# A change to a kernel

A Trainium2 kernel in raw Bass. Each change is traced through the code before it is run; then its result is given, and at the end why.

## The inputs

From the reference program:

~~~python
kernel_name = 'mk_seq_postln_d1_jaxref_r8_83fcb6'
~~~

The reference program's inputs, by name, type and shape:

~~~text
L0_attn_X: float32 [1, 2048, 256]
L0_attn_Wq: float32 [256, 256]
L0_attn_bq: float32 [256]
L0_attn_Wk: float32 [256, 256]
L0_attn_bk: float32 [256]
L0_attn_Wv: float32 [256, 256]
L0_attn_bv: float32 [256]
L0_attn_Wo: float32 [256, 256]
L0_attn_bo: float32 [256]
L0_ffn_w_gate: int8 [256, 1024]
L0_ffn_w_up: int8 [256, 1024]
L0_ffn_w_down: int8 [1024, 256]
L0_ffn_s_gate: float32 [1024]
L0_ffn_s_up: float32 [1024]
L0_ffn_s_down: float32 [256]
~~~

## The kernel

This version passes the check below. Parts that the changes do not touch are left out, as marked.

~~~python
import math
import numpy as np
import concourse.bass as bass
from concourse import mybir
from contextlib import ExitStack
def layer_program(nc, X, Wq, bq, Wk, bk, Wv, bv, Wo, bo, w_gate, w_up, w_down, s_gate, s_up, s_down, out):
    f32, f32r, bf16 = mybir.dt.float32, mybir.dt.float32r, mybir.dt.bfloat16
    i8, i32 = mybir.dt.int8, mybir.dt.int32
    ALU = mybir.AluOpType
    ACT = mybir.ActivationFunctionType
    AXX = mybir.AxisListType.X
    MAX_ACROSS = bass.bass_isa.ReduceOp.max
    P = 128
    S, HID = X.shape[1], X.shape[2]
    NH = 16
    HD = HID // NH
    INTER = s_gate.shape[0]
    KO = HID // P
    TT = S // P
    CW = 512
    CH = S // CW
    TPC = TT // CH
    MT = INTER // P
    HPB = P // HD
    NQ = 4
    QUADS = NH // NQ
    STEPS = CH * QUADS
    UPS = TT
    UW = CW // HD
    SHIFT_ROWS = 2
    PROD = 1 + SHIFT_ROWS
    ROWS = PROD + 3 * HD
    HALF = 64
    VW = HD + 1
    NSLOT = 2
    HALVES = 6
    SCALE = float(HD) ** -0.5
    SAFE = 40.0
    EPS = 1e-5
    POLY = [0.4982859140894164613, 0.35375531691484622205, 0.10783493581371737526, 0.038644725022105762576,
            -0.0003985434765180381617, 0.0018775767000199889862]
    MONIC = [p / POLY[5] for p in POLY[:5]]
    EXP_FACTOR = 2.0 / POLY[5]
    TO_BITS = SCALE * math.log2(math.e) * 2 ** 23
    LOWEST = -126.0 * 2 ** 23
    FRACTION, ONE, EXPONENT, BIAS = 0x007FFFFF, 0x3F800000, 0x7F800000, 0x40000000
    with ExitStack() as ctx:
        arena_at = (nc.sbuf_base + 63) // 64 * 64
        place_at = [arena_at]
        def place(name, shape, dt, at=None):
            size = int(np.prod(shape[1:])) * {f32: 4, f32r: 4, i32: 4, bf16: 2, i8: 1}[dt]
            where = place_at[0] if at is None else at
            if at is None:
                place_at[0] += (size + 63) // 64 * 64
            return nc.alloc_sbuf_tensor_at(name, shape, dt, offset=where)
        def region(size):
            at = place_at[0]
            place_at[0] += size
            return at
        KB = 1024
# ... lines 61 to 71 left out
        sdown_b = place("sdown_b", [P, HID], f32)
# ... lines 73 to 85 left out
        stats = place("stats", [P, TT, 6], f32)
        mean_var = place("mean_var", [P, TT, 2], f32)
        var_eps = place("var_eps", [P, TPC], f32)
        rstd = place("rstd", [P, TT], f32)
        neg_mean = place("neg_mean", [P, TT], f32)
        warm = place("warm", [P, TPC], f32)
        log_factor = place("log_factor", [P, 1], f32)
        minus_half = place("minus_half", [P, TPC], f32)
# ... lines 94 to 96 left out
        x_by = x_tok[:].rearrange("p (j c) n -> p j c n", c=CH)
        at_parts = region(32 * KB)
        k_part = [place(f"k_part{i}", [P, 2, S], f32r, at_parts + 16 * KB * i) for i in range(KO)]
        wd = place("wd", [P, MT, HID], f32r, at_parts + 16 * KB)
        r_tmp = place("r_tmp", [P, TPC, HID], f32, at_parts + 24 * KB)
        out_tmp = place("out_tmp", [P, TPC, HID], f32, at_parts + 28 * KB)
# ... lines 103 to 115 left out
        h_hi = place("h_hi", [P, MT, CW], f32r, at + 16 * KB)
        h_lo = place("h_lo", [P, MT, CW], f32r, at + 32 * KB)
# ... lines 118 to 127 left out
        at_dram = nc.dram_tensor("at_dram", [CH, HD, NH, VW, UW], f32).ap()
        ps = ctx.enter_context(nc.psum_tensor("ps", [P, 8, CW], f32))
        ACC = 6
        def sem(name):
            return ctx.enter_context(nc.semaphore(name))
# ... lines 133 to 190 left out
        ln1_sum = sem("ln1_sum")
# ... lines 192 to 197 left out
        yt_ready = sem("yt_ready")
        gate_up_psum = sem("gate_up_psum")
        gate_up_free = sem("gate_up_free")
        silu_done = sem("silu_done")
        h_hi_ready = sem("h_hi_ready")
        h_ready = sem("h_ready")
        down_psum = sem("down_psum")
        down_free = sem("down_free")
        ln2_sum = sem("ln2_sum")
        ln2_stat = sem("ln2_stat")
        ln2_gate = sem("ln2_gate")
        ln2_aggr = sem("ln2_aggr")
        ln2_var = sem("ln2_var")
        ln2_rstd = sem("ln2_rstd")
        ln2_ready = sem("ln2_ready")
        tail_sum = sem("tail_sum")
        tail_mean = sem("tail_mean")
        tail_scaled = sem("tail_scaled")
        stored = sem("stored")
        block = ctx.enter_context(nc.Block())
        x_view = X.rearrange("a (j d c u) n -> (a j) d u c n", d=CH, c=CH, u=UW)
        out_view = out.rearrange("a (j d c u) n -> (a c) d u j n", d=CH, c=CH, u=UW)
        FFN_BANK = 7
        SCALE_AT, WO_AT, TURN_AT = 7, 10, 13
        LAST = CH - 1
        QK = [(c, k) for c in range(CH) for k in (0, 2, 1, 3)]
        NQK = len(QK)
        QK_BANKS = 4
        X_BANK = 6
        WARM_BANK, WARM_BEFORE, WARM_BEHIND = 5, 24, 8
        V_BANK = [4, 5, 2, 3, 4, 5, 7, 6]
        NORM_BANK = [6, 7, 0, 1]
        LAST_SQUARES = NQK - 4
        QUERY = 16 * 2 * NQ
        SHIFT = 16 * NQ
        def loaded(s):
            return QUERY + (s // 2) * (QUERY + SHIFT)
        def keys_of(quad):
            return 16 * 2 * NQ * 2 if quad == 0 else 16 * (2 * NQ + 2)
        def poly_tiles(s):
            if s < 2:
                return []
            if s > QUADS and s % QUADS == 1:
                return [10]
            if s > QUADS and s % QUADS == 2:
                return [4, 10]
            return [2, 7, 12]
        def value_order(s):
            behind = {2: 6, 4: 8, 7: 11, 10: 15, 12: 15}
            late = {behind[kt]: kt for kt in poly_tiles(s)}
            others = [kt for kt in range(UPS) if kt not in poly_tiles(s)]
            return [late[i] if i in late else others.pop(0) for i in range(UPS)]
        ORDER = [value_order(s) for s in range(STEPS)]
        BY_POLY = [2 * (UPS * s + kt) for s in range(STEPS) for kt in poly_tiles(s)]
        POLY_NO = {g: n for n, g in enumerate(BY_POLY)}
        BY_ACT = [g for g in range(2 * UPS * STEPS) if g not in POLY_NO]
        ACT_NO = {g: n for n, g in enumerate(BY_ACT)}
        def products_of(g):
            s, kt = g // 2 // UPS, g // 2 % UPS
            return UPS * s + (kt if g % 2 else ORDER[s].index(kt)) + 1
        def part_of(c, k, part):
            if k < 2:
                return qy[:, c, k, part, :]
            return k_part[k - 2][:, part, c * CW:(c + 1) * CW]
        @block.sync
        def _(sp):
            def load_weight(i, w):
                sp.dma_start(w_raw[:, i, :].rearrange("p (k n) -> p k n", k=KO),
                             w.rearrange("(k p) n -> p k n", p=P)).then_inc(w_loaded[i], 16)
            def load_x(j):
                for d in range(CH):
                    sp.dma_start(x_tok[UW * d:UW * (d + 1), TPC * j:TPC * (j + 1), :], x_view[j, d]
                                 ).then_inc(x_loaded[j], 16)
# ... lines 271 to 313 left out
            def load_queries(s, slot, done):
                for hh in range(NQ):
                    load_q(s, slot, hh, done)
            def load_shift(s, slot, done):
                for hh in range(NQ):
                    at, row = HALF * (hh % 2) + 1, NQ * s + hh
                    sp.dma_start(q_slot[slot].bitcast(f32)[at:at + SHIFT_ROWS, hh // 2, :],
                                 shift.bitcast(f32)[row:row + 1, :, :]).then_inc(done, 16)
            def move_out(s):
                c = s // QUADS
                for hh in range(NQ):
                    sp.dma_start(at_dram[c, :, NQ * (s % QUADS) + hh, :, :].rearrange("r d u -> d r u"),
                                 attn_q[s % 2][32 * hh:32 * hh + VW, :, :]).then_inc(at_put[s % 2], 16)
            def move_in(c):
                for i in range(2):
                    sp.wait_ge(at_put[i], 16 * NQ * (QUADS // 2) * (c + 1))
                if c:
                    sp.wait_ge(wo_psum, 2 * c)
                for ko in range(KO):
                    sp.dma_start(at32[:, ko, :, :], at_dram[c, HPB * ko:HPB * (ko + 1), :, :, :]
                                 .rearrange("r h d u -> (r h) d u")).then_inc(at_moved, 16)
# ... lines 335 to 374 left out
                if s % QUADS == QUADS - 1:
                    move_in(s // QUADS)
            for c in range(LAST):
                sp.wait_ge(ln2_ready, c + 1)
                for d in range(CH):
                    sp.dma_start(out_view[c, d], out_tmp[UW * d:UW * (d + 1), :, :]).then_inc(stored, 16)
            for b in range(2):
                sp.wait_ge(ln2_ready, LAST + b + 1)
                sp.wait_ge(tail_scaled, b + 1)
                for d in range(2):
                    sp.dma_start(out_view[LAST, d, :, 2 * b:2 * b + 2, :], out_tmp[UW * d:UW * (d + 1), 2 * b:2 * b + 2, :]
                                 ).then_inc(stored, 16)
            sp.wait_ge(stored, 16 * CH * (LAST + 2))
        @block.gpsimd
        def _(pool):
            steps = [0]
            def then(instruction):
                steps[0] += 1
                instruction.then_inc(pool_step, 1)
                pool.wait_ge(pool_step, steps[0])
            then(nc.gpsimd.memset(ident[:], 0.0))
            nc.gpsimd.affine_select(out=ident[:], in_=ident[:], compare_op=ALU.not_equal, fill=1.0, base=0,
                                    pattern=[[-1, P]], channel_multiplier=1).then_inc(consts_ready, 1)
            then(nc.gpsimd.memset(head_sum[:], 1.0))
            then(nc.gpsimd.affine_select(out=head_sum[:], in_=head_sum[:], compare_op=ALU.is_ge, fill=0.0, base=0,
                                         pattern=[[-HD, 32]], channel_multiplier=1))
            nc.gpsimd.affine_select(out=head_sum[:], in_=head_sum[:], compare_op=ALU.is_ge, fill=0.0, base=HD - 1,
                                    pattern=[[HD, 32]], channel_multiplier=-1).then_inc(consts_ready, 1)
            nc.gpsimd.memset(minus_half[:], -0.5).then_inc(warm_ready, 1)
            pool.wait_ge(warm_ready, 1)
            for half in range(2):
                nc.gpsimd.memset(k_stack[0].bitcast(f32)[HALF * half:HALF * half + PROD, :, :], 1.0
                                 ).then_inc(ones_ready, 1)
                pool.wait_ge(ones_ready, half + 1)
            pool.wait_ge(w_ready, 3)
            nc.gpsimd.memset(v_all[:, :, :, HD:VW], 1.0).then_inc(v_ones, 1)
            for n in range(LAST_SQUARES):
                c, k = QK[n]
                part = part_of(c, k, 0).bitcast(f32)
                pool.wait_ge(hi_ready, n + 1)
                nc.gpsimd.tensor_tensor(squares[:, k, c * CW:(c + 1) * CW], part, part, ALU.mult
                                        ).then_inc(squares_pool, 1)
            pool.wait_ge(norms_ready, 3)
            nc.gpsimd.partition_all_reduce(norm_all[:], norm_qk[:], P, MAX_ACROSS).then_inc(norms_reduced, 1)
            pool.wait_ge(bo_loaded, 16)
            pool.wait_ge(xt_ready, 2 * CH)
            for t in range(0, TT, 2):
                nc.gpsimd.tensor_tensor(x_tok[:, t:t + 2, :], x_tok[:, t:t + 2, :],
                                        bo_b[:].unsqueeze(1).to_broadcast([P, 2, HID]), ALU.add
                                        ).then_inc(bo_added, 1)
            def ln1_power(c):
                pool.wait_ge(ln1_var, c + 1)
                nc.gpsimd.tensor_tensor(rstd[:, TPC * c:TPC * (c + 1)], var_eps[:], minus_half[:], ALU.pow
                                        ).then_inc(ln1_rstd, 1)
            pool.wait_ge(late_loaded, 16 * 3)
            for c in range(LAST):
                ln1_power(c)
            pool.wait_ge(scores_ready, 2 * UPS * (STEPS - QUADS + 1))
            nc.gpsimd.tensor_copy(wg[:], gate8[:].bitcast(i8)).then_inc(ffn_w_ready, 1)
            nc.gpsimd.tensor_copy(wu[:], up8[:].bitcast(i8)).then_inc(ffn_w_ready, 1)
            pool.wait_ge(poly_done, len(BY_POLY))
            nc.gpsimd.tensor_copy(wd[:], down8[:].bitcast(i8)).then_inc(ffn_w_ready, 1)
            ln1_power(LAST)
            for c in range(LAST):
                pool.wait_ge(ln2_var, c + 1)
                nc.gpsimd.tensor_tensor(rstd[:, 0:TPC], var_eps[:], minus_half[:], ALU.pow).then_inc(ln2_rstd, 1)
            pool.wait_ge(down_free, 2 * LAST + 1)
            nc.gpsimd.tensor_tensor(r_tmp[:, 0:2, :], r_tmp[:, 0:2, :], x_by[:, 0:2, LAST, :], ALU.add
                                    ).then_inc(tail_sum, 1)
            for b in range(2):
                pool.wait_ge(ln2_var, LAST + b + 1)
                nc.gpsimd.tensor_tensor(rstd[:, 2 * b:2 * b + 2], var_eps[:, 2 * b:2 * b + 2],
                                        minus_half[:, 0:2], ALU.pow).then_inc(ln2_rstd, 1)
        @block.scalar
        def _(act):
            act.dma_start(w_raw[:, 0, :].rearrange("p (k n) -> p k n", k=KO),
                          Wq.rearrange("(k p) n -> p k n", p=P)).then_inc(w_loaded[0], 16)
            for d in range(2, CH):
                act.dma_start(x_tok[UW * d:UW * (d + 1), 0:TPC, :], x_view[0, d]).then_inc(x_loaded[0], 16)
            act.dma_start(bq_c[:], bq.rearrange("(k p) -> p k", p=P),
                          allow_slow_non_contiguous=True).then_inc(bias_loaded, 16)
            act.dma_start(bk_c[:], bk.rearrange("(k p) -> p k", p=P),
                          allow_slow_non_contiguous=True).then_inc(bias_loaded, 16)
            act.wait_ge(warm_ready, 1)
            nc.scalar.activation(warm[:], minus_half[:], ACT.Exp).then_inc(warm_ready, 1)
            def hi_of_w(i):
                act.wait_ge(w_loaded[i], 16)
                nc.scalar.copy(w_hi[:, i, :, :], w_raw[:, i, :].rearrange("p (k n) -> p k n", k=KO)
                               ).then_inc(w_hi_ready, 1)
            def hi_of_x(c):
                for ko in range(KO):
                    t = KO * c + ko
                    act.wait_ge(xt_psum, t + 1)
                    nc.scalar.copy(xt_hi[:, ko, c * CW:(c + 1) * CW], ps[:, X_BANK + ko, :]
                                   ).then_inc(xt_hi_ready, 1)
# ... lines 470 to 473 left out
            for n, (c, k) in enumerate(QK):
                b_c = bq_c if k < 2 else bk_c
                if n == 0:
                    act.wait_ge(bias_loaded, 16 * 2)
                act.wait_ge(proj_psum, n + 1)
                nc.scalar.activation(part_of(c, k, 0), ps[:, n % QK_BANKS, :], ACT.Identity,
                                     bias=b_c[:, k % 2:k % 2 + 1]).then_inc(hi_ready, 1)
                if n >= LAST_SQUARES:
                    act.wait_ge(hi_ready, n + 1)
                    nc.scalar.activation(squares[:, k, c * CW:(c + 1) * CW], part_of(c, k, 0).bitcast(f32), ACT.Square
                                         ).then_inc(squares_act, 1)
                if n % 4 == 1 and c + 1 < CH:
                    hi_of_x(c + 1)
            act.wait_ge(v_psum, TT // 2)
            act.wait_ge(factor_ready, 1)
            waited = 0
            for n, g in enumerate(BY_ACT):
                ring = g % 3
                act.wait_ge(scores_ready, g + 1)
                if n >= HALVES and products_of(BY_ACT[n - HALVES]) > waited:
                    waited = products_of(BY_ACT[n - HALVES])
                    act.wait_ge(pv_done, waited)
                nc.scalar.activation(
                    probs[:, n % HALVES, :, :].rearrange("p a b -> p (a b)"),
                    ps[:, 2 * ring:2 * ring + 2, :].rearrange("p a b -> p (a b)"),
                    ACT.Exp, bias=log_factor[:], scale=SCALE).then_inc(exp_done, 1)
            act.wait_ge(warm_ready, 2)
            nc.scalar.activation(warm[:], minus_half[:], ACT.Silu)
            act.wait_ge(scales_loaded, 16 * 3)
            def h_high(u):
                act.wait_ge(gate_up_free, u + 1)
                nc.scalar.copy(h_hi[:, u % MT, :], h32[:, u % 2, :]).then_inc(h_hi_ready, 1)
            for u in range(CH * MT):
                act.wait_ge(gate_up_psum, u + 1)
                if u >= 2:
                    act.wait_ge(gate_up_free, u - 1)
                nc.scalar.activation(sg[:, u % 2, :], ps[:, u % 2, :], ACT.Silu, scale=sgate_c[:, u % MT:u % MT + 1]
                                     ).then_inc(silu_done, 1)
                if u % MT:
                    h_high(u - 1)
                if u % MT == MT - 1:
                    h_high(u)
            act.wait_ge(stored, 16 * CH * LAST)
            for b in range(2):
                i = 2 * b
                act.wait_ge(tail_mean, b + 1)
                nc.scalar.activation(out_tmp[:, i, :], r_tmp[:, i, :], ACT.Identity, scale=rstd[:, i:i + 1],
                                     bias=neg_mean[:, i:i + 1]).then_inc(tail_scaled, 1)
                act.wait_ge(ln2_ready, LAST + b + 1)
                act.wait_ge(tail_scaled, b + 1)
                for d in range(2, CH):
                    act.dma_start(out_view[LAST, d, :, i:i + 2, :], out_tmp[UW * d:UW * (d + 1), i:i + 2, :]
                                  ).then_inc(stored, 16)
        @block.vector
        def _(dve):
            steps = [0]
            def then(instruction):
                steps[0] += 1
                instruction.then_inc(dve_step, 1)
                dve.wait_ge(dve_step, steps[0])
# ... lines 534 to 539 left out
            def lo_of_w(i):
                dve.wait_ge(w_hi_ready, i + 1)
                nc.vector.tensor_tensor(w_lo[:, i, :, :], w_raw[:, i, :].rearrange("p (k n) -> p k n", k=KO),
                                        w_hi[:, i, :, :].bitcast(f32), ALU.subtract).then_inc(w_ready, 1)
            def lo_of_x(c):
                for ko in range(KO):
                    dve.wait_ge(xt_hi_ready, KO * c + ko + 1)
                    nc.vector.tensor_tensor(xt_lo[:, ko, c * CW:(c + 1) * CW], ps[:, X_BANK + ko, :],
                                            xt_hi[:, ko, c * CW:(c + 1) * CW].bitcast(f32), ALU.subtract
                                            ).then_inc(xt_ready, 1)
# ... lines 550 to 567 left out
            def save_v(p):
                dve.wait_ge(v_psum, p + 1)
                nc.vector.tensor_tensor(
                    v_all[:, 2 * p:2 * p + 2, :, 0:HD],
                    ps[:, V_BANK[p], :].rearrange("p (t h d) -> p t h d", t=2, d=HD),
                    bv_b[:].rearrange("p (h d) -> p h d", d=HD).unsqueeze(1).to_broadcast([P, 2, NH, HD]),
                    ALU.add).then_inc(v_ready, 1)
# ... lines 575 to 582 left out
            def write_bound(slot):
                for half in range(2):
                    row = q_slot[slot][HALF * half:HALF * half + 1, :, :]
                    nc.vector.tensor_scalar(row, row.bitcast(f32), bound_neg[HALF * half:HALF * half + 1, 0:1], None,
                                            ALU.add).then_inc(bound_ready, 1)
# ... lines 588 to 595 left out
            with dve.If(need_exact > 0):
# ... lines 597 to 608 left out
                turned = ps[0:HALF, 0, :]
                nc.vector.tensor_scalar(shift[:, 0, :], turned, -1.0, None, ALU.mult).then_inc(gen_split, 1)
                dve.wait_ge(gen_split, 1)
                nc.vector.scalar_tensor_tensor(shift_rest[:], turned, -1.0, shift[:, 0, :].bitcast(f32), ALU.mult,
                                               ALU.subtract).then_inc(gen_split, 1)
                dve.wait_ge(gen_split, 2)
                nc.vector.tensor_copy(shift[:, 1, :], shift_rest[:]).then_inc(gen_split, 1)
            def save_attn(s):
                dve.wait_ge(pv_done, UPS * (s + 1))
                if s >= 2:
                    dve.wait_ge(at_put[s % 2], 16 * NQ * (s // 2))
                nc.vector.tensor_copy(attn_q[s % 2][:], ps[:, ACC, :].rearrange("p (u r) -> p r u", r=HD)
                                      ).then_inc(attn_saved, 1)
            def scale_attn(c):
                dve.wait_ge(at_moved, 16 * KO * (c + 1))
                nc.vector.reciprocal(den[:], at32[:, :, HD, :]).then_inc(den_ready, 1)
                dve.wait_ge(den_ready, c + 1)
                nc.vector.tensor_tensor(at32[:, :, 0:HD, :], at32[:, :, 0:HD, :],
                                        den[:].unsqueeze(2).to_broadcast([P, KO, HD, UW]), ALU.mult
                                        ).then_inc(attn_scaled, 1)
            def ln1_add(c, b):
                bank = FFN_BANK if c < LAST else 6 + b
                dve.wait_ge(wo_psum, 2 * c + b + 1)
                nc.vector.tensor_tensor(x_by[:, 2 * b:2 * b + 2, c, :], x_by[:, 2 * b:2 * b + 2, c, :],
                                        ps[:, bank, :].rearrange("p (a b) -> p a b", a=2), ALU.add
                                        ).then_inc(ln1_sum, 1)
            def ln1_stats(c):
                for j in range(TPC):
                    dve.wait_ge(ln1_sum, 2 * c + j // 2 + 1)
                    last = nc.vector.bn_stats(stats[:, TPC * c + j, :], x_by[:, j, c, :])
                then(last)
                for t in range(TPC * c, TPC * (c + 1)):
                    last = nc.vector.bn_aggr(mean_var[:, t, :], stats[:, t, :])
                then(last)
                if c:
                    dve.wait_ge(ln1_rstd, c)
                nc.vector.tensor_scalar(var_eps[:], mean_var[:, TPC * c:TPC * (c + 1), 1], EPS, None, ALU.add
                                        ).then_inc(ln1_var, 1)
            def ln1_scale(c):
                dve.wait_ge(ln1_rstd, c + 1)
                for j in range(TPC):
                    t = TPC * c + j
                    nc.vector.tensor_scalar(x_by[:, j, c, :], x_by[:, j, c, :], mean_var[:, t, 0:1], rstd[:, t:t + 1],
                                            ALU.subtract, ALU.mult).then_inc(ln1_ready, 1)
            def ln1_parts(c, ko):
                bank = FFN_BANK if c < LAST else 6 + ko
                dve.wait_ge(yt_psum, KO * c + ko + 1)
                nc.vector.tensor_copy(qy[:, c, ko, 0, :], ps[:, bank, :]).then_inc(yt_hi_ready, 1)
                dve.wait_ge(yt_hi_ready, KO * c + ko + 1)
                nc.vector.tensor_tensor(qy[:, c, ko, 1, :], ps[:, bank, :], qy[:, c, ko, 0, :].bitcast(f32), ALU.subtract
                                        ).then_inc(yt_ready, 1)
            def exponentials(n):
                g = BY_POLY[n]
# ... lines 662 to 707 left out
                        ln1_parts(c, 1)
            save_attn(STEPS - 1)
            dve.wait_ge(scales_loaded, 16 * 3)
            def ln2_step(c, step):
                if step == 0:
                    for b in range(2):
                        dve.wait_ge(down_psum, c * TPC + 2 * b + 2)
                        nc.vector.tensor_tensor(r_tmp[:, 2 * b:2 * b + 2, :], ps[:, 4 + 2 * b:6 + 2 * b, 0:HID],
                                                sdown_b[:].unsqueeze(1).to_broadcast([P, 2, HID]), ALU.mult
                                                ).then_inc(down_free, 1)
                elif step == 1:
                    dve.wait_ge(down_free, 2 * c + 2)
                    nc.vector.tensor_tensor(r_tmp[:], r_tmp[:], x_by[:, :, c, :], ALU.add).then_inc(ln2_sum, 1)
                elif step == 2:
                    dve.wait_ge(ln2_sum, c + 1)
                    for i in range(TPC):
                        last = nc.vector.bn_stats(stats[:, i, :], r_tmp[:, i, :])
                    last.then_inc(ln2_stat, 1)
                elif step == 3:
                    dve.wait_ge(ln2_stat, c + 1)
                    for i in range(TPC):
                        last = nc.vector.bn_aggr(mean_var[:, i, :], stats[:, i, :])
                    last.then_inc(ln2_aggr, 1)
                    dve.wait_ge(ln2_aggr, c + 1)
                    nc.vector.tensor_scalar(var_eps[:], mean_var[:, 0:TPC, 1], EPS, None, ALU.add
                                            ).then_inc(ln2_var, 1)
                else:
                    dve.wait_ge(ln2_rstd, c + 1)
                    if c:
                        dve.wait_ge(stored, 16 * CH * c)
                    for i in range(TPC):
                        last = nc.vector.tensor_scalar(out_tmp[:, i, :], r_tmp[:, i, :], mean_var[:, i, 0:1],
                                                       rstd[:, i:i + 1], ALU.subtract, ALU.mult)
                    last.then_inc(ln2_ready, 1)
            def h_low(u):
                dve.wait_ge(h_hi_ready, u + 1)
                nc.vector.tensor_tensor(h_lo[:, u % MT, :], h32[:, u % 2, :], h_hi[:, u % MT, :].bitcast(f32),
                                        ALU.subtract).then_inc(h_ready, 1)
            for c in range(CH):
                for m in range(MT):
                    u = c * MT + m
                    if c and m < 5:
                        ln2_step(c - 1, m)
                    dve.wait_ge(silu_done, u + 1)
                    if u >= 2:
                        dve.wait_ge(h_ready, u - 1)
                    nc.vector.scalar_tensor_tensor(h32[:, u % 2, :], ps[:, 2 + u % 2, :], sup_c[:, m:m + 1],
                                                   sg[:, u % 2, :], ALU.mult, ALU.mult).then_inc(gate_up_free, 1)
                    if m:
                        h_low(u - 1)
                    if m == MT - 1:
                        h_low(u)
                    if u == SCALE_AT:
                        scale_attn(LAST)
                    if u == WO_AT - 1:
                        ln1_add(LAST, 0)
                        ln1_add(LAST, 1)
                        ln1_stats(LAST)
                    if u == WO_AT:
                        ln1_scale(LAST)
                    if u == TURN_AT - 1:
                        ln1_parts(LAST, 0)
                        ln1_parts(LAST, 1)
            def tail_scale_down(b):
                dve.wait_ge(down_psum, LAST * TPC + 2 * b + 2)
                nc.vector.tensor_tensor(r_tmp[:, 2 * b:2 * b + 2, :], ps[:, 4 + 2 * b:6 + 2 * b, 0:HID],
                                        sdown_b[:].unsqueeze(1).to_broadcast([P, 2, HID]), ALU.mult
                                        ).then_inc(down_free, 1)
            def tail_stats(b):
                for i in range(2 * b, 2 * b + 2):
                    last = nc.vector.bn_stats(stats[:, i, :], r_tmp[:, i, :])
                last.then_inc(ln2_stat, 1)
                dve.wait_ge(ln2_stat, LAST + b + 1)
                for i in range(2 * b, 2 * b + 2):
                    last = nc.vector.bn_aggr(mean_var[:, i, :], stats[:, i, :])
                last.then_inc(ln2_aggr, 1)
                dve.wait_ge(ln2_aggr, LAST + b + 1)
                nc.vector.tensor_scalar(var_eps[:, 2 * b:2 * b + 2], mean_var[:, 2 * b:2 * b + 2, 1], EPS, None,
                                        ALU.add).then_inc(ln2_var, 1)
            tail_scale_down(0)
            tail_scale_down(1)
            dve.wait_ge(down_free, 2 * CH)
            nc.vector.tensor_tensor(r_tmp[:, 2:4, :], r_tmp[:, 2:4, :], x_by[:, 2:4, LAST, :], ALU.add
                                    ).then_inc(ln2_sum, 1)
            dve.wait_ge(tail_sum, 1)
            tail_stats(0)
            dve.wait_ge(ln2_sum, CH)
            tail_stats(1)
            dve.wait_ge(stored, 16 * CH * LAST)
            for b in range(2):
                i = 2 * b
                dve.wait_ge(ln2_rstd, LAST + b + 1)
                nc.vector.scalar_tensor_tensor(neg_mean[:, i:i + 1], mean_var[:, i, 0:1], -1.0, rstd[:, i:i + 1],
                                               ALU.mult, ALU.mult).then_inc(tail_mean, 1)
                nc.vector.tensor_scalar(out_tmp[:, i + 1, :], r_tmp[:, i + 1, :], mean_var[:, i + 1, 0:1],
                                        rstd[:, i + 1:i + 2], ALU.subtract, ALU.mult).then_inc(ln2_ready, 1)
        @block.tensor
        def _(pe):
            def keep_busy(count):
                for _ in range(count):
                    nc.tensor.transpose(ps[:, WARM_BANK, 0:P], ident[:], ident[:])
# ... lines 809 to 821 left out
            keep_busy(WARM_BEHIND)
            def products(dst, hi_w, lo_w, hi_x, lo_x, first=False):
                terms = [(w, x, ko) for w, x in ((hi_w, hi_x), (hi_w, lo_x), (lo_w, hi_x)) for ko in range(KO)]
                for n, (w, x, ko) in enumerate(terms):
# ... lines 826 to 955 left out
                                            prob, start=(kt == 0), stop=(kt == TT - 1))
                last.then_inc(pv_done, 1)
            def project_out(c, b):
                bank = FFN_BANK if c < LAST else 6 + b
                if b == 0:
                    pe.wait_ge(attn_scaled, c + 1)
                if c == 0 and b == 0:
                    pe.wait_ge(w_loaded[3], 16)
                if b == 0 and c == LAST:
                    pe.wait_ge(down_free, 2)
                if b == 0 and c:
                    pe.wait_ge(yt_ready, KO * c)
                if b == 1 and c < LAST:
                    pe.wait_ge(ln1_sum, 2 * c + 1)
                for half in range(2):
                    j = 2 * b + half
                    for ko in range(KO):
                        last = nc.tensor.matmul(ps[:, bank, half * HID:(half + 1) * HID],
                                                at32[:, ko, CH * j:CH * (j + 1), :].rearrange("p d u -> p (d u)"),
                                                wo[:, ko, :], start=(ko == 0), stop=(ko == KO - 1))
                last.then_inc(wo_psum, 1)
            def turn_y(c, ko):
                bank = FFN_BANK if c < LAST else 6 + ko
                if ko == 0:
                    pe.wait_ge(ln1_ready, TPC * (c + 1))
                elif c < LAST:
                    pe.wait_ge(yt_ready, KO * c + 1)
                for j in range(TPC):
                    last = nc.tensor.transpose(ps[:, bank, j * P:(j + 1) * P], x_by[:, j, c, ko * P:(ko + 1) * P],
                                               ident[:])
                last.then_inc(yt_psum, 1)
            UNITS = UPS * STEPS
# ... lines 988 to 1001 left out
            def down(u):
                c, m = u // MT, u % MT
                pe.wait_ge(h_ready, u + 1)
                if u == 0:
                    pe.wait_ge(ffn_w_ready, 3)
                    pe.wait_ge(attn_saved, STEPS)
                if m == 0 and c == 1:
                    pe.wait_ge(yt_ready, KO * CH)
                if m == 0 and c >= 2:
                    pe.wait_ge(down_free, 2 * c)
                for i in range(TPC):
                    for j, h in enumerate((h_hi, h_lo)):
                        last = nc.tensor.matmul(ps[:, 4 + i, 0:HID], h[:, m, i * P:(i + 1) * P], wd[:, m, :],
                                                start=(m == 0 and j == 0), stop=(m == MT - 1 and j == 1))
                    if m == MT - 1:
                        last.then_inc(down_psum, 1)
            for u in range(CH * MT):
                c, m = u // MT, u % MT
                if u == WO_AT:
                    project_out(LAST, 0)
                    project_out(LAST, 1)
                if u == TURN_AT:
                    turn_y(LAST, 0)
                    turn_y(LAST, 1)
                if m == 0 and c < LAST:
                    pe.wait_ge(yt_ready, KO * (c + 1))
                if u >= 2:
                    pe.wait_ge(gate_up_free, u - 1)
                for w, bank in ((wg, u % 2), (wu, 2 + u % 2)):
                    for ko in range(KO):
                        for part in range(2):
                            last = nc.tensor.matmul(ps[:, bank, :], w[:, ko, m * P:(m + 1) * P], qy[:, c, ko, part, :],
                                                    start=(ko == 0 and part == 0), stop=(ko == KO - 1 and part == 1))
                last.then_inc(gate_up_psum, 1)
                if m == MT - 1:
                    for b in range(c * MT, (c + 1) * MT):
                        down(b)
_INS = ['L0_attn_X', 'L0_attn_Wq', 'L0_attn_bq', 'L0_attn_Wk', 'L0_attn_bk', 'L0_attn_Wv', 'L0_attn_bv', 'L0_attn_Wo',
        'L0_attn_bo', 'L0_ffn_w_gate', 'L0_ffn_w_up', 'L0_ffn_w_down', 'L0_ffn_s_gate', 'L0_ffn_s_up', 'L0_ffn_s_down']
def kernel(**inputs):
    import concourse.bacc as _bacc
    from concourse.bass_utils import run_bass_kernel_spmd as _run
    nc = _bacc.Bacc("TRN2", target_bir_lowering=False, num_devices=1)
    arrays, args = {}, []
    for name in _INS:
        a = np.ascontiguousarray(inputs[name])
        if a.dtype == np.int8:
            a = a.view(np.int32)
        arrays[f"in_{name}"] = a
        args.append(nc.dram_tensor(f"in_{name}", a.shape, mybir.dt.from_np(a.dtype), kind="ExternalInput").ap())
    shape = np.shape(inputs['L0_attn_X'])
    args.append(nc.dram_tensor("out_0", shape, mybir.dt.float32, kind="ExternalOutput").ap())
    layer_program(nc, *args)
    r = _run(nc, [arrays], core_ids=[0])
    return r.results[0]["out_0"]
~~~

## The check

Each version is built for the chip and then run in the instruction-level simulator with its race detector on. The run must end, and the outputs must be finite and agree with the reference within bounds. A version can fail by a data race, a semaphore race, a deadlock, NaN or inf, wrong values, a read of memory that it has not written, or a refusal by the build. The simulator fills memory that was never written with NaN and refuses most reads of bytes that still belong to an earlier tile.

## Change 1, to the kernel above

~~~diff
--- before.py
+++ after.py
@@ -210,16 +210,21 @@
         ln2_var = sem("ln2_var")
         ln2_rstd = sem("ln2_rstd")
         ln2_ready = sem("ln2_ready")
+        tail_scaled = sem("tail_scaled")
         tail_sum = sem("tail_sum")
-        tail_mean = sem("tail_mean")
-        tail_scaled = sem("tail_scaled")
+        tail_stat = sem("tail_stat")
+        tail_aggr = sem("tail_aggr")
+        tail_var = sem("tail_var")
+        tail_rstd = sem("tail_rstd")
+        tail_ready = sem("tail_ready")
         stored = sem("stored")
         block = ctx.enter_context(nc.Block())
         x_view = X.rearrange("a (j d c u) n -> (a j) d u c n", d=CH, c=CH, u=UW)
         out_view = out.rearrange("a (j d c u) n -> (a c) d u j n", d=CH, c=CH, u=UW)
         FFN_BANK = 7
-        SCALE_AT, WO_AT, TURN_AT = 7, 10, 13
         LAST = CH - 1
+        def late_bank(c, i, first):
+            return FFN_BANK if c < LAST else first + 2 * i
         QK = [(c, k) for c in range(CH) for k in (0, 2, 1, 3)]
         NQK = len(QK)
         QK_BANKS = 4
@@ -375,16 +380,14 @@
                 if s % QUADS == QUADS - 1:
                     move_in(s // QUADS)
             for c in range(LAST):
-                sp.wait_ge(ln2_ready, c + 1)
+                sp.wait_ge(ln2_ready, 2 * c + 2)
                 for d in range(CH):
                     sp.dma_start(out_view[c, d], out_tmp[UW * d:UW * (d + 1), :, :]).then_inc(stored, 16)
-            for b in range(2):
-                sp.wait_ge(ln2_ready, LAST + b + 1)
-                sp.wait_ge(tail_scaled, b + 1)
+            for i in range(TPC):
+                sp.wait_ge(tail_ready, i + 1)
                 for d in range(2):
-                    sp.dma_start(out_view[LAST, d, :, 2 * b:2 * b + 2, :], out_tmp[UW * d:UW * (d + 1), 2 * b:2 * b + 2, :]
-                                 ).then_inc(stored, 16)
-            sp.wait_ge(stored, 16 * CH * (LAST + 2))
+                    sp.dma_start(out_view[LAST, d, :, i, :], out_tmp[UW * d:UW * (d + 1), i, :]).then_inc(stored, 16)
+            sp.wait_ge(stored, 16 * CH * (LAST + TPC))
         @block.gpsimd
         def _(pool):
             steps = [0]
@@ -434,17 +437,17 @@
             nc.gpsimd.tensor_copy(wu[:], up8[:].bitcast(i8)).then_inc(ffn_w_ready, 1)
             pool.wait_ge(poly_done, len(BY_POLY))
             nc.gpsimd.tensor_copy(wd[:], down8[:].bitcast(i8)).then_inc(ffn_w_ready, 1)
-            ln1_power(LAST)
             for c in range(LAST):
+                pool.wait_ge(down_free, 2 * c + 2)
+                nc.gpsimd.tensor_tensor(r_tmp[:], r_tmp[:], x_by[:, :, c, :], ALU.add).then_inc(ln2_sum, 1)
                 pool.wait_ge(ln2_var, c + 1)
                 nc.gpsimd.tensor_tensor(rstd[:, 0:TPC], var_eps[:], minus_half[:], ALU.pow).then_inc(ln2_rstd, 1)
-            pool.wait_ge(down_free, 2 * LAST + 1)
-            nc.gpsimd.tensor_tensor(r_tmp[:, 0:2, :], r_tmp[:, 0:2, :], x_by[:, 0:2, LAST, :], ALU.add
-                                    ).then_inc(tail_sum, 1)
-            for b in range(2):
-                pool.wait_ge(ln2_var, LAST + b + 1)
-                nc.gpsimd.tensor_tensor(rstd[:, 2 * b:2 * b + 2], var_eps[:, 2 * b:2 * b + 2],
-                                        minus_half[:, 0:2], ALU.pow).then_inc(ln2_rstd, 1)
+                if c == 0:
+                    ln1_power(LAST)
+            for i in range(TPC):
+                pool.wait_ge(tail_var, i + 1)
+                nc.gpsimd.tensor_tensor(rstd[:, i:i + 1], var_eps[:, i:i + 1], minus_half[:, 0:1], ALU.pow
+                                        ).then_inc(tail_rstd, 1)
         @block.scalar
         def _(act):
             act.dma_start(w_raw[:, 0, :].rearrange("p (k n) -> p k n", k=KO),
@@ -513,17 +516,10 @@
                     h_high(u - 1)
                 if u % MT == MT - 1:
                     h_high(u)
-            act.wait_ge(stored, 16 * CH * LAST)
-            for b in range(2):
-                i = 2 * b
-                act.wait_ge(tail_mean, b + 1)
-                nc.scalar.activation(out_tmp[:, i, :], r_tmp[:, i, :], ACT.Identity, scale=rstd[:, i:i + 1],
-                                     bias=neg_mean[:, i:i + 1]).then_inc(tail_scaled, 1)
-                act.wait_ge(ln2_ready, LAST + b + 1)
-                act.wait_ge(tail_scaled, b + 1)
+            for i in range(TPC):
+                act.wait_ge(tail_ready, i + 1)
                 for d in range(2, CH):
-                    act.dma_start(out_view[LAST, d, :, i:i + 2, :], out_tmp[UW * d:UW * (d + 1), i:i + 2, :]
-                                  ).then_inc(stored, 16)
+                    act.dma_start(out_view[LAST, d, :, i, :], out_tmp[UW * d:UW * (d + 1), i, :]).then_inc(stored, 16)
         @block.vector
         def _(dve):
             steps = [0]
@@ -627,7 +623,7 @@
                                         den[:].unsqueeze(2).to_broadcast([P, KO, HD, UW]), ALU.mult
                                         ).then_inc(attn_scaled, 1)
             def ln1_add(c, b):
-                bank = FFN_BANK if c < LAST else 6 + b
+                bank = late_bank(c, b, 1)
                 dve.wait_ge(wo_psum, 2 * c + b + 1)
                 nc.vector.tensor_tensor(x_by[:, 2 * b:2 * b + 2, c, :], x_by[:, 2 * b:2 * b + 2, c, :],
                                         ps[:, bank, :].rearrange("p (a b) -> p a b", a=2), ALU.add
@@ -651,7 +647,7 @@
                     nc.vector.tensor_scalar(x_by[:, j, c, :], x_by[:, j, c, :], mean_var[:, t, 0:1], rstd[:, t:t + 1],
                                             ALU.subtract, ALU.mult).then_inc(ln1_ready, 1)
             def ln1_parts(c, ko):
-                bank = FFN_BANK if c < LAST else 6 + ko
+                bank = late_bank(c, ko, 0)
                 dve.wait_ge(yt_psum, KO * c + ko + 1)
                 nc.vector.tensor_copy(qy[:, c, ko, 0, :], ps[:, bank, :]).then_inc(yt_hi_ready, 1)
                 dve.wait_ge(yt_hi_ready, KO * c + ko + 1)
@@ -708,37 +704,32 @@
                         ln1_parts(c, 1)
             save_attn(STEPS - 1)
             dve.wait_ge(scales_loaded, 16 * 3)
-            def ln2_step(c, step):
-                if step == 0:
-                    for b in range(2):
-                        dve.wait_ge(down_psum, c * TPC + 2 * b + 2)
-                        nc.vector.tensor_tensor(r_tmp[:, 2 * b:2 * b + 2, :], ps[:, 4 + 2 * b:6 + 2 * b, 0:HID],
-                                                sdown_b[:].unsqueeze(1).to_broadcast([P, 2, HID]), ALU.mult
-                                                ).then_inc(down_free, 1)
-                elif step == 1:
-                    dve.wait_ge(down_free, 2 * c + 2)
-                    nc.vector.tensor_tensor(r_tmp[:], r_tmp[:], x_by[:, :, c, :], ALU.add).then_inc(ln2_sum, 1)
-                elif step == 2:
-                    dve.wait_ge(ln2_sum, c + 1)
-                    for i in range(TPC):
-                        last = nc.vector.bn_stats(stats[:, i, :], r_tmp[:, i, :])
-                    last.then_inc(ln2_stat, 1)
-                elif step == 3:
-                    dve.wait_ge(ln2_stat, c + 1)
-                    for i in range(TPC):
-                        last = nc.vector.bn_aggr(mean_var[:, i, :], stats[:, i, :])
-                    last.then_inc(ln2_aggr, 1)
-                    dve.wait_ge(ln2_aggr, c + 1)
-                    nc.vector.tensor_scalar(var_eps[:], mean_var[:, 0:TPC, 1], EPS, None, ALU.add
-                                            ).then_inc(ln2_var, 1)
-                else:
-                    dve.wait_ge(ln2_rstd, c + 1)
-                    if c:
-                        dve.wait_ge(stored, 16 * CH * c)
-                    for i in range(TPC):
-                        last = nc.vector.tensor_scalar(out_tmp[:, i, :], r_tmp[:, i, :], mean_var[:, i, 0:1],
-                                                       rstd[:, i:i + 1], ALU.subtract, ALU.mult)
-                    last.then_inc(ln2_ready, 1)
+            def scale_down(c):
+                for b in range(2):
+                    dve.wait_ge(down_psum, c * TPC + 2 * b + 2)
+                    nc.vector.tensor_tensor(r_tmp[:, 2 * b:2 * b + 2, :], ps[:, 4 + 2 * b:6 + 2 * b, 0:HID],
+                                            sdown_b[:].unsqueeze(1).to_broadcast([P, 2, HID]), ALU.mult
+                                            ).then_inc(down_free, 1)
+            def ln2_stats(c, b):
+                dve.wait_ge(ln2_sum, c + 1)
+                for i in range(2 * b, 2 * b + 2):
+                    last = nc.vector.bn_stats(stats[:, i, :], r_tmp[:, i, :])
+                last.then_inc(ln2_stat, 1)
+            def ln2_variance(c):
+                dve.wait_ge(ln2_stat, 2 * c + 2)
+                for i in range(TPC):
+                    last = nc.vector.bn_aggr(mean_var[:, i, :], stats[:, i, :])
+                last.then_inc(ln2_aggr, 1)
+                dve.wait_ge(ln2_aggr, c + 1)
+                nc.vector.tensor_scalar(var_eps[:], mean_var[:, 0:TPC, 1], EPS, None, ALU.add).then_inc(ln2_var, 1)
+            def ln2_scale(c, b):
+                dve.wait_ge(ln2_rstd, c + 1)
+                if c and b == 0:
+                    dve.wait_ge(stored, 16 * CH * c)
+                for i in range(2 * b, 2 * b + 2):
+                    last = nc.vector.tensor_scalar(out_tmp[:, i, :], r_tmp[:, i, :], mean_var[:, i, 0:1],
+                                                   rstd[:, i:i + 1], ALU.subtract, ALU.mult)
+                last.then_inc(ln2_ready, 1)
             def h_low(u):
                 dve.wait_ge(h_hi_ready, u + 1)
                 nc.vector.tensor_tensor(h_lo[:, u % MT, :], h32[:, u % 2, :], h_hi[:, u % MT, :].bitcast(f32),
@@ -746,8 +737,11 @@
             for c in range(CH):
                 for m in range(MT):
                     u = c * MT + m
-                    if c and m < 5:
-                        ln2_step(c - 1, m)
+                    if c and m == 0:
+                        scale_down(c - 1)
+                    if c == 1 and m == 0:
+                        ln1_add(LAST, 0)
+                        ln1_add(LAST, 1)
                     dve.wait_ge(silu_done, u + 1)
                     if u >= 2:
                         dve.wait_ge(h_ready, u - 1)
@@ -757,50 +751,44 @@
                         h_low(u - 1)
                     if m == MT - 1:
                         h_low(u)
-                    if u == SCALE_AT:
-                        scale_attn(LAST)
-                    if u == WO_AT - 1:
-                        ln1_add(LAST, 0)
-                        ln1_add(LAST, 1)
-                        ln1_stats(LAST)
-                    if u == WO_AT:
-                        ln1_scale(LAST)
-                    if u == TURN_AT - 1:
-                        ln1_parts(LAST, 0)
-                        ln1_parts(LAST, 1)
-            def tail_scale_down(b):
-                dve.wait_ge(down_psum, LAST * TPC + 2 * b + 2)
-                nc.vector.tensor_tensor(r_tmp[:, 2 * b:2 * b + 2, :], ps[:, 4 + 2 * b:6 + 2 * b, 0:HID],
-                                        sdown_b[:].unsqueeze(1).to_broadcast([P, 2, HID]), ALU.mult
-                                        ).then_inc(down_free, 1)
-            def tail_stats(b):
-                for i in range(2 * b, 2 * b + 2):
-                    last = nc.vector.bn_stats(stats[:, i, :], r_tmp[:, i, :])
-                last.then_inc(ln2_stat, 1)
-                dve.wait_ge(ln2_stat, LAST + b + 1)
-                for i in range(2 * b, 2 * b + 2):
-                    last = nc.vector.bn_aggr(mean_var[:, i, :], stats[:, i, :])
-                last.then_inc(ln2_aggr, 1)
-                dve.wait_ge(ln2_aggr, LAST + b + 1)
-                nc.vector.tensor_scalar(var_eps[:, 2 * b:2 * b + 2], mean_var[:, 2 * b:2 * b + 2, 1], EPS, None,
-                                        ALU.add).then_inc(ln2_var, 1)
-            tail_scale_down(0)
-            tail_scale_down(1)
-            dve.wait_ge(down_free, 2 * CH)
-            nc.vector.tensor_tensor(r_tmp[:, 2:4, :], r_tmp[:, 2:4, :], x_by[:, 2:4, LAST, :], ALU.add
-                                    ).then_inc(ln2_sum, 1)
-            dve.wait_ge(tail_sum, 1)
+                    if c and m in (2, 3):
+                        ln2_stats(c - 1, m - 2)
+                    if c and m == 4:
+                        ln2_variance(c - 1)
+                    if c and m in (5, 6):
+                        ln2_scale(c - 1, m - 5)
+                if c == 0:
+                    scale_attn(LAST)
+                if c == 1:
+                    ln1_stats(LAST)
+                    ln1_scale(LAST)
+                if c == 2:
+                    ln1_parts(LAST, 0)
+                    ln1_parts(LAST, 1)
+            def tail_stats(i):
+                dve.wait_ge(down_psum, LAST * TPC + i + 1)
+                nc.vector.tensor_tensor(r_tmp[:, i, :], ps[:, 4 + i, 0:HID], sdown_b[:], ALU.mult
+                                        ).then_inc(tail_scaled, 1)
+                dve.wait_ge(tail_scaled, i + 1)
+                nc.vector.tensor_tensor(r_tmp[:, i, :], r_tmp[:, i, :], x_by[:, i, LAST, :], ALU.add
+                                        ).then_inc(tail_sum, 1)
+                dve.wait_ge(tail_sum, i + 1)
+                nc.vector.bn_stats(stats[:, i, :], r_tmp[:, i, :]).then_inc(tail_stat, 1)
+                dve.wait_ge(tail_stat, i + 1)
+                nc.vector.bn_aggr(mean_var[:, i, :], stats[:, i, :]).then_inc(tail_aggr, 1)
+                dve.wait_ge(tail_aggr, i + 1)
+                nc.vector.tensor_scalar(var_eps[:, i:i + 1], mean_var[:, i, 1:2], EPS, None, ALU.add
+                                        ).then_inc(tail_var, 1)
+            def tail_norm(i):
+                dve.wait_ge(tail_rstd, i + 1)
+                nc.vector.tensor_scalar(out_tmp[:, i, :], r_tmp[:, i, :], mean_var[:, i, 0:1], rstd[:, i:i + 1],
+                                        ALU.subtract, ALU.mult).then_inc(tail_ready, 1)
             tail_stats(0)
-            dve.wait_ge(ln2_sum, CH)
-            tail_stats(1)
             dve.wait_ge(stored, 16 * CH * LAST)
-            for b in range(2):
-                i = 2 * b
-                dve.wait_ge(ln2_rstd, LAST + b + 1)
-                nc.vector.scalar_tensor_tensor(neg_mean[:, i:i + 1], mean_var[:, i, 0:1], -1.0, rstd[:, i:i + 1],
-                                               ALU.mult, ALU.mult).then_inc(tail_mean, 1)
-                nc.vector.tensor_scalar(out_tmp[:, i + 1, :], r_tmp[:, i + 1, :], mean_var[:, i + 1, 0:1],
-                                        rstd[:, i + 1:i + 2], ALU.subtract, ALU.mult).then_inc(ln2_ready, 1)
+            for i in range(1, TPC):
+                tail_stats(i)
+                tail_norm(i - 1)
+            tail_norm(TPC - 1)
         @block.tensor
         def _(pe):
             def keep_busy(count):
@@ -956,13 +944,13 @@
                                             prob, start=(kt == 0), stop=(kt == TT - 1))
                 last.then_inc(pv_done, 1)
             def project_out(c, b):
-                bank = FFN_BANK if c < LAST else 6 + b
+                bank = late_bank(c, b, 1)
                 if b == 0:
                     pe.wait_ge(attn_scaled, c + 1)
                 if c == 0 and b == 0:
                     pe.wait_ge(w_loaded[3], 16)
                 if b == 0 and c == LAST:
-                    pe.wait_ge(down_free, 2)
+                    pe.wait_ge(gate_up_free, MT)
                 if b == 0 and c:
                     pe.wait_ge(yt_ready, KO * c)
                 if b == 1 and c < LAST:
@@ -975,7 +963,9 @@
                                                 wo[:, ko, :], start=(ko == 0), stop=(ko == KO - 1))
                 last.then_inc(wo_psum, 1)
             def turn_y(c, ko):
-                bank = FFN_BANK if c < LAST else 6 + ko
+                bank = late_bank(c, ko, 0)
+                if ko == 0 and c == LAST:
+                    pe.wait_ge(gate_up_free, 3 * MT - 1)
                 if ko == 0:
                     pe.wait_ge(ln1_ready, TPC * (c + 1))
                 elif c < LAST:
@@ -1005,24 +995,26 @@
                 if u == 0:
                     pe.wait_ge(ffn_w_ready, 3)
                     pe.wait_ge(attn_saved, STEPS)
-                if m == 0 and c == 1:
-                    pe.wait_ge(yt_ready, KO * CH)
-                if m == 0 and c >= 2:
+                if m == 0 and c:
                     pe.wait_ge(down_free, 2 * c)
                 for i in range(TPC):
-                    for j, h in enumerate((h_hi, h_lo)):
-                        last = nc.tensor.matmul(ps[:, 4 + i, 0:HID], h[:, m, i * P:(i + 1) * P], wd[:, m, :],
-                                                start=(m == 0 and j == 0), stop=(m == MT - 1 and j == 1))
+                    last = down_tile(m, i)
                     if m == MT - 1:
                         last.then_inc(down_psum, 1)
+            def down_tile(m, i):
+                for j, h in enumerate((h_hi, h_lo)):
+                    last = nc.tensor.matmul(ps[:, 4 + i, 0:HID], h[:, m, i * P:(i + 1) * P], wd[:, m, :],
+                                            start=(m == 0 and j == 0), stop=(m == MT - 1 and j == 1))
+                return last
             for u in range(CH * MT):
                 c, m = u // MT, u % MT
-                if u == WO_AT:
+                if u == MT:
                     project_out(LAST, 0)
                     project_out(LAST, 1)
-                if u == TURN_AT:
-                    turn_y(LAST, 0)
-                    turn_y(LAST, 1)
+                if u == MT + 1:
+                    pe.wait_ge(ln1_sum, 2 * CH)
+                if m == 0 and c == LAST:
+                    pe.wait_ge(yt_ready, KO * CH)
                 if m == 0 and c < LAST:
                     pe.wait_ge(yt_ready, KO * (c + 1))
                 if u >= 2:
@@ -1033,9 +1025,18 @@
                             last = nc.tensor.matmul(ps[:, bank, :], w[:, ko, m * P:(m + 1) * P], qy[:, c, ko, part, :],
                                                     start=(ko == 0 and part == 0), stop=(ko == KO - 1 and part == 1))
                 last.then_inc(gate_up_psum, 1)
-                if m == MT - 1:
+                if m == MT - 1 and c == LAST - 1:
+                    turn_y(LAST, 0)
+                    turn_y(LAST, 1)
+                if m == MT - 1 and c < LAST:
                     for b in range(c * MT, (c + 1) * MT):
                         down(b)
+            pe.wait_ge(h_ready, CH * MT)
+            pe.wait_ge(down_free, 2 * LAST)
+            for i in range(TPC):
+                for m in range(MT):
+                    last = down_tile(m, i)
+                last.then_inc(down_psum, 1)
 _INS = ['L0_attn_X', 'L0_attn_Wq', 'L0_attn_bq', 'L0_attn_Wk', 'L0_attn_bk', 'L0_attn_Wv', 'L0_attn_bv', 'L0_attn_Wo',
         'L0_attn_bo', 'L0_ffn_w_gate', 'L0_ffn_w_up', 'L0_ffn_w_down', 'L0_ffn_s_gate', 'L0_ffn_s_up', 'L0_ffn_s_down']
 def kernel(**inputs):
~~~

### Trace

**1. The hunks.**
- Semaphores: `tail_mean` goes; `tail_stat`, `tail_aggr`, `tail_var`, `tail_rstd` and `tail_ready` come. `SCALE_AT, WO_AT, TURN_AT` go; `late_bank` comes.
- SP: `ln2_ready` threshold becomes 2c+2; tail stores become per tile; the final `stored` total changes.
- Pool: the residual add on `r_tmp` moves here for c<LAST; `ln1_power(LAST)` moves after c=0; tail pow per tile.
- ACT: the tail activation goes; only DMAs remain.
- DVE: `ln1_add`/`ln1_parts` banks change; `ln2_step` is split into four functions; chunk LAST's work is spread over c=0,1,2; new tail.
- PE: `project_out(LAST)` moves to u=MT, `turn_y(LAST)` to the end of chunk 2; waits and banks change; the last down products run per tile after the loop.

**2. Sizes.** `V_BANK` has 8 entries for TT//2, so TT=16, S=2048, CH=4, TPC=4, LAST=3. KO=2, since `X_BANK + ko` runs from 6 to 7; thus HID=256. `h_hi` takes 2 KiB per MT and has 16 KiB, and `wd` has 8 KiB at 1 KiB per MT: MT=8. The unit loop is u=0..31. No SBUF tensor is added, so there is no space question.

**3. Does `project_out(LAST)` overwrite live gate/up banks?** `1 + 2 * b` gives banks 1 and 3. Gate/up uses `u % 2` and `2 + u % 2`: u=7 has banks 1,3; u=8 has 0,2; u=9 has 1,3. At u=8 PE waits `gate_up_free, MT`, that is 8, meaning DVE has finished the u=7 product. That product waited `silu_done` 8, so ACT's read of bank 1 is over too. DVE then reads banks 1,3 in `ln1_add(LAST, b)` after `wo_psum` 7 and 8. PE reaches u=9 and waits `ln1_sum, 2 * CH` = 8 before refilling 1,3. Meanwhile u=8 works in 0,2. No bank is shared at once.

**4. Can that placement deadlock?** PE at u=8 needs `attn_scaled` 4. DVE issues `scale_attn(LAST)` after c=0's loop, with no need of u=8. It needs `at_moved` 128, from `move_in(3)`, which needs `wo_psum` 6 (chunks 0 to 2) and `at_put`; SP issues this before its `ln2_ready` waits. On DVE, c=1, m=0 runs `scale_down(0)` (`down_psum` 2 and 4, posted by down(7) before project_out) and then `ln1_add`. PE's downs 0..7 need `h_ready` up to 8, incremented by `h_low(7)` inside c=0. All producers come earlier. The chain moves.

**5. The turn of y, banks 0 and 2.** It is issued after gate/up u=23 (banks 1,3). `gate_up_free, 3 * MT - 1` is 23, so u=22, the last user of 0,2, has been read by ACT and DVE. It also needs `ln1_ready` 16, given by `ln1_scale(LAST)` after c=1. DVE reaches `ln1_parts(LAST, ko)` after c=2's loop; its `yt_psum` 7 and 8 come from PE without needing DVE further. At u=24 PE waits `yt_ready` 8, so the reads of banks 0,2 and the writes of `qy[:, 3]` are complete before gate/up uses them. Clear.

**6. Down banks 4..7.** `down(8)` formerly waited for `yt_ready` 8 because the late work used 6,7. Those banks are no longer used by LAST, and `down_free` 2c replaces it: 2 for c=1, 4 for c=2, and 6 before the final tiles. `scale_down(c)` increments twice, for c=0,1,2, total 6. The first down still waits `attn_saved, STEPS`, and `save_attn(STEPS - 1)` follows the earlier `ln1_parts` calls in DVE order, which covers FFN_BANK 7. In the final loop each tile has its own bank, start at m=0,j=0 and stop at m=7,j=1, so the whole-bank clearing of accumulate bits that the Trainium skill's PSUM page describes harms no open group.

**7. h slots.** ACT refills `h_hi[:, 0]` at u=24 only after gate/up 24. The tensor-engine page of the Trainium skill states that matmuls complete in program order, so downs 16..23 are finished by then. For chunk 3, `h_ready` 32 precedes the final reads, and nothing writes after it.

**8. `r_tmp`, first trip.** DVE `scale_down(0)` makes `down_free` 2; Pool waits 2, adds, `ln2_sum` 1; DVE's `ln2_stats(0, b)` waits 1. The next overwrite, `scale_down(1)` at u=16, follows that wait and `ln2_scale(0, 1)` at m=6 on DVE. At u=24 the same holds with 2. Tail writes follow `ln2_sum` 3. Pool's x_by chunk c was finished by DVE well before `down_free`. All operands are SBUF, legal for Pool.

**9. `var_eps` and `rstd` shared between ln1 and ln2.** Sequence: DVE writes for ln2 c=0 (previous reader closed by `ln1_rstd` 3); Pool reads, `ln2_rstd` 1. DVE waits that in `ln2_scale(0, 0)`, and then `ln1_stats(3)` overwrites. Pool, after c=0, waits `ln1_var` 4 and writes `rstd[12:16]`; DVE waits `ln1_rstd` 4 before ln2 c=1 writes at u=20. Does Pool order match? Its c=1 add needs `down_free` 4 from u=16, after `ln1_scale(LAST)`. It does. For the tail, DVE waited `ln2_rstd` 3 before writing `var_eps[:, 0:1]`. `rstd[0:4]` readers precede the next `ln2_var` or `tail_var` on DVE.

**10. Same-engine reads on DVE.** The vector page says the drain does not make a read-after-write safe. `mean_var` is covered by `ln2_aggr`/`tail_aggr`, `stats` by `ln2_stat` 2c+2 and `tail_stat`. `r_tmp` in the tail: `tail_scaled`, then `tail_sum` i+1. Tail reads of `x_by[:, i, LAST, :]` follow `yt_psum`, which PE gave only after `ln1_ready` 16. `ln1_stats(LAST)` waits `ln1_sum` 7 and 8. Covered.

**11. Output counts.** `ln2_ready` rises twice per chunk: 2, 4, 6 matches 2c+2. `ln2_scale(c, 0)` waits `stored` 64c before reuse; the next chunk's stores cannot start earlier, so the totals are exact. DVE waits 192 after `tail_stats(0)`, before any `tail_norm`, so neither SP nor ACT adds tail increments to that count. Final: 192 + 4 tiles × 4 DMAs × 16 = 448 = 16·4·(3+4). Each DMA is [32,256] on both sides. The d=0,1 and d=2,3 split covers all 128 partitions.

**12. Tail loop.** i=0: bank 4 after `down_psum` 13; i=1 bank 5 after 14; i=3 bank 7 after 16. `tail_norm(i-1)` waits `tail_rstd` i, from Pool on `tail_var` i; Pool's earlier work is complete by then. PE writes only banks still ahead. No removed name is used in the printed code; `neg_mean` is merely unused.

**13. Weighing.** No fault was found. The riskiest new access is the borrowing of gate/up banks, 1,3 at u=8 and 0,2 after u=23; `pe.wait_ge(gate_up_free, MT)`, `ln1_sum, 2 * CH`, `gate_up_free, 3 * MT - 1` and `yt_ready, KO * CH` close both ends. Some DVE lines are left out, a small residue of doubt. The forecast is a pass.

Verdict before the run: it passes the check (chance of passing: 90 in 100).

### Result

The version passed the check.

## Why change 1 passed

A near version deadlocked:

~~~text
DeadlockException: Deadlock detected!
simulate(): machine quiescent with 36 timeline(s) still parked — deadlock:
  core 0 I-1333: parked on SemWait { wait: SyncWait { sync_type: semaphore, id: 151, ant_name: Some("scores_ready"), wait_mode: sem_ge_imm, wait_value: Some(197), wait_reg: None }, receive_overhead_ns: 8 }
  core 0 I-2769: parked on SemWait { wait: SyncWait { sync_type: semaphore, id: 174, ant_name: Some("yt_psum"), wait_mode: sem_ge_imm, wait_value: Some(1), wait_reg: None }, receive_overhead_ns: 7 }
[cut]
~~~

From that version to this one:

~~~diff
--- before.py
+++ after.py
@@ -965,8 +965,8 @@
             def turn_y(c, ko):
                 bank = late_bank(c, ko, 0)
+                if ko == 0 and c == LAST:
+                    pe.wait_ge(gate_up_free, 3 * MT - 1)
                 if ko == 0:
                     pe.wait_ge(ln1_ready, TPC * (c + 1))
-                if ko == 0 and c == LAST:
-                    pe.wait_ge(gate_up_free, 3 * MT - 1)
                 elif c < LAST:
                     pe.wait_ge(yt_ready, KO * c + 1)
~~~

The easiest place to break was the wait order in `turn_y`. That function also serves c < LAST, and its second wait hangs on an `elif`. Here `pe.wait_ge(gate_up_free, 3 * MT - 1)` stands first as a separate `if`, so `elif c < LAST` still pairs with `if ko == 0:`. Only ko=1 therefore waits `yt_ready, KO * c + 1`.

In the near version the new `if ko == 0 and c == LAST:` stood between them, and the `elif` paired with it. For c=0, ko=0 that asked for `yt_ready` 1 before the transposes that raise `yt_psum` to 1. `ln1_parts(0, 0)` waits `yt_psum, KO * c + ko + 1`, which is 1, before it can raise `yt_ready`: a cycle. The message fits: one instruction is parked on `yt_psum` 1, likely that DVE wait. Another is parked on `scores_ready` 197, likely ACT at g=196 (step 6, kt 2, not in `poly_tiles(6)`), short of scores from the stopped PE. The pairing rule is Python's, read from the code; the message supplies the stop.

For the new LAST work, `gate_up_free, MT`, `ln1_sum, 2 * CH`, `gate_up_free, 3 * MT - 1` and `yt_ready, KO * CH` order the borrowed banks 1, 3, 0, 2. The pass does not settle chip behaviour.

The trace in hindsight. Step 13 decided the forecast, resting on steps 3 to 6 for the borrowed banks; their values recount: `gate_up_free` 8 and 23, `ln1_sum` 8, `yt_ready` 8, `down_free` 2, 4, 6. The final `stored` total, 448, also recounts.

Step 5 traced `turn_y` for LAST alone and did not check which `if` the `elif c < LAST` belongs to for c=0 to 2, the one place the near version broke. Step 6 rests on left-out lines for the earlier `ln1_parts` calls, and step 13 admits that residue. The result settles it for the simulator.

To carry over. When a special-case `if` is added to a function shared by all chunks, check which `if` an existing `elif` now follows, and run its waits for the first chunk as well as the last.
